# Masked single-query attention over 200 items per user with projections

A Trainium2 kernel in raw Bass, and a series of changes to it. Each change is traced through the code, then its result is given.

The kernel treats 512 users as four blocks of 128, and PE runs a loop over the blocks in which `done` is 16, 32, 48 and 64. For each block it scores the items into `ps_scores`, transposes the exponentials, weighs the values into `ps_context` (in the last block also into `ps_late`), and transposes and projects the context. VectorE builds the biased scores, repeats and places weights, and reduces `ps_context` to `context`; ScalarE computes the exponentials, places queries and weights, and stores results. GpSimd prepares constants and repeats the half of the weights, while SP loads keys into two slots and values into `value_a` and `value_b`. Every order between engines comes from semaphores, many of which rise by `ROUND` = 16 per block; the second value half of the last block is taken in pieces after the loop.

## The reference

~~~python
import numpy as np
import jax
import jax.numpy as jnp
def _softmax(x, axis=-1):
    return jax.nn.softmax(x, axis=axis)
def _gelu(x):
    return jax.nn.gelu(x, approximate=True)
def _silu(x):
    return jax.nn.silu(x)
def _sigmoid(x):
    return jax.nn.sigmoid(x)
def _layernorm(x, axis=-1, eps=1e-05):
    m = jnp.mean(x, axis=axis, keepdims=True)
    v = jnp.var(x, axis=axis, keepdims=True)
    return (x - m) / jnp.sqrt(v + eps)
def _scatter_add(tgt, idx, src, axis=0):
    return tgt.at[idx].add(src)
def _segment_sum(src, seg, n):
    return jax.ops.segment_sum(src, seg, n)
kernel_name = 'mk_rec_standalone_d1_rec_r8_fbc810'
def setup_inputs(seed: int=0):
    np.random.seed(seed)
    _w = jnp.asarray
    def _rec_inputs():
        import jax
        import jax.numpy as jnp
        _rk = jax.random.key(seed)
        r_target_key = -0.00154741 + 1.00114 * jax.random.normal(jax.random.fold_in(_rk, 1), (512, 64), jnp.float32)
        r_item_keys = -0.00010897 + 0.999902 * jax.random.normal(jax.random.fold_in(_rk, 2), (512, 200, 64), jnp.float32)
        r_item_values = 0.000157846 + 1.00013 * jax.random.normal(jax.random.fold_in(_rk, 3), (512, 200, 64), jnp.float32)
        r_mask = jax.random.randint(jax.random.fold_in(_rk, 4), (512, 200), 0, 2, jnp.int32)
        return (r_target_key, r_item_keys, r_item_values, r_mask)
    r_target_key, r_item_keys, r_item_values, r_mask = _rec_inputs()
    def _L0_rec_setup():
        import jax, jax.numpy as jnp
        import numpy as np
        B, L, D = (512, 200, 64)
        key = jax.random.key(seed)
        ks = jax.random.split(key, 7)
        target_key = jax.random.normal(ks[0], (B, D), dtype=jnp.float32)
        item_keys = jax.random.normal(ks[1], (B, L, D), dtype=jnp.float32)
        item_values = jax.random.normal(ks[2], (B, L, D), dtype=jnp.float32)
        mask = jax.random.randint(ks[3], (B, L), 0, 2, dtype=jnp.int32)
        scale = 1.0 / np.sqrt(D)
        W_target = jax.random.uniform(ks[4], (D, D), jnp.float32, -scale, scale)
        W_item = jax.random.uniform(ks[5], (D, D), jnp.float32, -scale, scale)
        W_value = jax.random.uniform(ks[6], (D, D), jnp.float32, -scale, scale)
        return {'target_key': target_key, 'item_keys': item_keys, 'item_values': item_values, 'mask': mask, 'W_target': W_target, 'W_item': W_item, 'W_value': W_value}
    _L0_rec_all = _L0_rec_setup()
    _L0_rec_in = {k: v for k, v in _L0_rec_all.items() if k in ('W_target', 'W_item', 'W_value')}
    del _L0_rec_all
    return {'r_target_key': r_target_key, 'r_item_keys': r_item_keys, 'r_item_values': r_item_values, 'r_mask': r_mask, 'L0_rec_W_target': _L0_rec_in['W_target'], 'L0_rec_W_item': _L0_rec_in['W_item'], 'L0_rec_W_value': _L0_rec_in['W_value']}
def reference(r_target_key, r_item_keys, r_item_values, r_mask, L0_rec_W_target, L0_rec_W_item, L0_rec_W_value):
    import jax
    import jax.numpy as jnp
    def _L0_rec_ref(target_key, item_keys, item_values, mask, W_target, W_item, W_value):
        import jax, jax.numpy as jnp
        import numpy as np
        B, L, D = (512, 200, 64)
        scaler = jnp.float32(D) ** 0.5
        q = target_key @ W_target.T
        k = jnp.einsum('bld,ed->ble', item_keys, W_item)
        v = jnp.einsum('bld,ed->ble', item_values, W_value)
        scores = jnp.einsum('bd,bld->bl', q, k) / scaler
        scores = scores + -100000000.0 * (1.0 - mask.astype(scores.dtype))
        w = jax.nn.softmax(scores, axis=1)
        return jnp.einsum('bl,bld->bd', w, v)
    y = _L0_rec_ref(r_target_key, r_item_keys, r_item_values, r_mask, L0_rec_W_target, L0_rec_W_item, L0_rec_W_value)
    return y
_drawn_inputs = setup_inputs
def setup_inputs(seed=0):
    import zlib
    import numpy as np
    out = dict(_drawn_inputs(seed))
    spreads = {}
    factors = {}
    for name, (base, spread) in spreads.items():
        noise = np.random.default_rng([zlib.crc32(name.encode()), seed]).standard_normal(out[name].shape)
        drawn = base * np.exp(spread * noise) if base else spread * noise
        out[name] = jnp.asarray(drawn.astype(out[name].dtype))
    for name, factor in factors.items():
        out[name] = (out[name] * factor).astype(out[name].dtype)
    return out
~~~

## The kernel

This version passes the check below.

~~~python
from contextlib import ExitStack
import concourse.bass as bass
from concourse import mybir
ALU = mybir.AluOpType
ACT = mybir.ActivationFunctionType
F32 = mybir.dt.float32
AX_X = mybir.AxisListType.X
P = 128
GRP = 4
GU = P // GRP
NT = 2
QUADS = GU // 4
QUADS_T = QUADS // NT
OCT = 8
OCTS = GU // OCT
OCTS_T = OCTS // NT
PAIRS_T = GU // 2 // NT
FULL = 128
HALF = 64
EIGHTH = 8
REPS = P // EIGHTH
PITCH_Q = GU + 4
PITCH_O = GU + OCT
PITCH_OH = GU + 2 * OCT
PITCH_P = GU + 2
LATE = GU // NT
MASKED = 1.0e8
ROUND = 16
def masked_attention_kernel(nc, first, keys, values_a, values_b, out):
    B, D = out.shape
    L = FULL + HALF + EIGHTH
    NBLK = B // P
    VB = 2 * D
    OB = OCT * D
    QB = 2 * L
    KCOLS = QUADS_T * GRP * QB
    W_TARGET = KCOLS
    W_ITEM = W_TARGET + D
    TARGETS = W_ITEM + D
    W_VALUE = TARGETS + B // 2
    MASK = W_VALUE + D
    FIRST = MASK + NBLK * L
    assert tuple(first.shape) == (P, FIRST)
    assert 2 * D == P and B == 4 * P
    A_HALF = OB
    A_FULL = A_HALF + GRP * OB
    A_COLS = A_FULL + OCTS_T * GRP * OB
    B_FULL = GRP * OB
    B_COLS = B_FULL + OCTS_T * GRP * OB
    CUTS = (0, 5, 7, PAIRS_T)
    out_blocks = out.rearrange("(n u) d -> n u d", u=P)
    with ExitStack() as ctx:
        def sb(name, shape, dt=F32):
            return ctx.enter_context(nc.sbuf_tensor(name, shape, dt))
        def psum(name, shape):
            return ctx.enter_context(nc.psum_tensor(name, shape, F32))
        def sem(name):
            return ctx.enter_context(nc.semaphore(name))
        key_room = sb("key_room", [P, KCOLS + FIRST])
        first_tile = key_room[:, KCOLS:]
        key_slot = (key_room[:, KCOLS:2 * KCOLS], key_room[:, 0:KCOLS])
        w_target = first_tile[:, W_TARGET:W_ITEM]
        w_item = first_tile[:, W_ITEM:TARGETS]
        targets = first_tile[:, TARGETS:W_VALUE]
        w_value_twice = first_tile[:, W_VALUE:MASK]
        mask = first_tile[:, MASK:FIRST].bitcast(mybir.dt.int32)
        value_a = sb("value_a", [P, A_COLS])
        value_b = sb("value_b", [P, B_COLS])
        w_both = sb("w_both", [P, 2 * D])
        mask_bias = sb("mask_bias", [P, NBLK, L])
        ident = sb("ident", [P, P])
        own_parity = sb("own_parity", [P, P // 2, 2])
        own_octet = sb("own_octet", [P, GRP, NT, OCTS_T, OCT])
        place_in_quad = sb("place_in_quad", [P, 4])
        in_pair = sb("in_pair", [P, 2])
        in_octet = sb("in_octet", [P, OCT])
        sta_query = sb("sta_query", [P, GRP, QUADS, PITCH_Q])
        sta_full = sb("sta_full", [P, GRP, OCTS, PITCH_O])
        sta_half = sb("sta_half", [P, GRP, NT, PITCH_OH])
        sta_eighth = sb("sta_eighth", [P, P])
        late_full = sb("late_full", [P, GRP, LATE + PAIRS_T * PITCH_P])
        second_biased = sb("second_biased", [P, L])
        biased = sb("biased", [P, L])
        neg_max = sb("neg_max", [P, 1])
        expd = sb("expd", [P, L])
        half_twice = sb("half_twice", [P, 2, HALF])
        eighth_again = sb("eighth_again", [P, REPS, EIGHTH])
        exp_sum = sb("exp_sum", [P, NBLK])
        inv_sum = sb("inv_sum", [P, NBLK])
        context_slots = sb("context_slots", [P, OCT, D])
        context = sb("context", [P, D])
        context_late = sb("context_late", [P, 2, D])
        context_t = sb("context_t", [P, P])
        result = sb("result", [P, NBLK, D])
        ps_query = [psum(f"ps_query{h}", [P, B // 2]) for h in range(2)]
        ps_scores = psum("ps_scores", [P, 512])
        ps_turn_full = psum("ps_turn_full", [P, 512])
        ps_turn_rest = psum("ps_turn_rest", [P, 512])
        ps_context = psum("ps_context", [P, 512])
        ps_late = psum("ps_late", [P, 512])
        ps_small = psum("ps_small", [P, 512])
        ps_full_t = ps_turn_full[:, 0:P]
        ps_half_t = ps_turn_rest[:, 0:P]
        ps_eighth_t = ps_turn_rest[:, P:2 * P]
        ps_w_both = ps_small[:, 256:256 + 2 * D]
        ps_context_t = ps_small[:, 0:P]
        ps_project = ps_small[:, P:P + D]
        s_key = [sem(f"s_key{s}") for s in range(NT)]
        s_value = [sem(f"s_value{s}") for s in range(NT)]
        s_value_piece = [sem(f"s_value_piece{c}") for c in range(len(CUTS))]
        s_key_used = sem("s_key_used")
        s_value_used = sem("s_value_used")
        s_fill = sem("s_fill")
        s_ident = sem("s_ident")
        s_parity = sem("s_parity")
        s_own = sem("s_own")
        s_places = sem("s_places")
        s_query_zero = sem("s_query_zero")
        s_full_zero = sem("s_full_zero")
        s_half_zero = sem("s_half_zero")
        s_late_zero = sem("s_late_zero")
        s_both = sem("s_both")
        s_both_copied = sem("s_both_copied")
        s_query = sem("s_query")
        s_sta_query = sem("s_sta_query")
        s_mask_bias = sem("s_mask_bias")
        s_second = sem("s_second")
        s_biased = sem("s_biased")
        s_neg_max = sem("s_neg_max")
        s_exp = sem("s_exp")
        s_half_twice = sem("s_half_twice")
        s_eighth_again = sem("s_eighth_again")
        s_inv_sum = sem("s_inv_sum")
        s_turn_full = sem("s_turn_full")
        s_turn_rest = sem("s_turn_rest")
        s_sta_full = sem("s_sta_full")
        s_sta_rest = sem("s_sta_rest")
        s_late_done = sem("s_late_done")
        s_late_full = sem("s_late_full")
        s_slots = sem("s_slots")
        s_context = sem("s_context")
        s_context_late = sem("s_context_late")
        s_context_t = sem("s_context_t")
        s_context_t_copied = sem("s_context_t_copied")
        s_project = sem("s_project")
        s_result = sem("s_result")
        s_stored = sem("s_stored")
        block = ctx.enter_context(nc.Block())
        @block.sync
        def _(sp):
            for n in range(NBLK):
                for s in range(NT):
                    if n > 0:
                        sp.wait_ge(s_key_used, NT * (n - 1) + s + 1)
                    if n == 0 and s == 0:
                        sp.dma_start(first_tile, first).then_inc(s_key[s], 16)
                    else:
                        sp.dma_start(key_slot[s], keys[n * NT + s - 1]).then_inc(s_key[s], 16)
                if n > 0:
                    sp.wait_ge(s_value_used, NT * (n - 1) + 1)
                sp.dma_start(value_a[:], values_a[n]).then_inc(s_value[0], 16)
                if n > 0:
                    sp.wait_ge(s_value_used, NT * n)
                if n < NBLK - 1:
                    sp.dma_start(value_b[:], values_b[n]).then_inc(s_value[1], 16)
                else:
                    begin = 0
                    for c, cut in enumerate(CUTS):
                        end = B_FULL + cut * GRP * VB
                        sp.dma_start(value_b[:, begin:end], values_b[n][:, begin:end]).then_inc(s_value_piece[c], 16)
                        begin = end
        @block.gpsimd
        def _(pool):
            nc.gpsimd.memset(ident[:], 0.0).then_inc(s_fill, 1)
            pool.wait_ge(s_fill, 1)
            nc.gpsimd.affine_select(out=ident[:], in_=ident[:], compare_op=ALU.not_equal, fill=1.0, base=0,
                                    pattern=[[-1, P]], channel_multiplier=1).then_inc(s_ident, 1)
            nc.gpsimd.memset(sta_full[:], 0.0).then_inc(s_full_zero, 1)
            nc.gpsimd.memset(sta_half[:], 0.0).then_inc(s_half_zero, 1)
            nc.gpsimd.memset(own_octet[:], 1.0).then_inc(s_fill, 1)
            pool.wait_ge(s_fill, 2)
            def keep_rows(tile, columns, first_row, done):
                base, pattern = first_row
                nc.gpsimd.affine_select(out=columns, in_=columns, compare_op=ALU.is_ge, fill=0.0, base=-base,
                                        pattern=[[-step, count] for step, count in pattern],
                                        channel_multiplier=1).then_inc(s_fill, 1)
                pool.wait_ge(s_fill, done)
                nc.gpsimd.affine_select(out=columns, in_=columns, compare_op=ALU.is_ge, fill=0.0,
                                        base=base + EIGHTH - 1, pattern=[[step, count] for step, count in pattern],
                                        channel_multiplier=-1).then_inc(s_own, 1)
            octet_rows = [[OCTS_T * EIGHTH, GRP], [EIGHTH, OCTS_T], [0, OCT]]
            keep_rows(own_octet, own_octet[:, :, 0], (0, octet_rows), 3)
            keep_rows(own_octet, own_octet[:, :, 1], (HALF, octet_rows), 4)
            nc.gpsimd.memset(late_full[:], 0.0).then_inc(s_late_zero, 1)
            for n in range(NBLK):
                pool.wait_ge(s_exp, ROUND * (n + 1))
                if n > 0:
                    pool.wait_ge(s_turn_rest, n)
                nc.gpsimd.tensor_copy(half_twice[:], expd[:, FULL:FULL + HALF].unsqueeze(1).to_broadcast([P, 2, HALF])) \
                    .then_inc(s_half_twice, ROUND)
        @block.scalar
        def _(act):
            act.wait_ge(s_both, 2)
            nc.scalar.mul(w_both[:], ps_w_both, float(D) ** -0.5).then_inc(s_both_copied, 1)
            def place_odd_queries(n):
                if n == 0:
                    act.wait_ge(s_query_zero, 1)
                    act.wait_ge(s_query, 1)
                else:
                    act.wait_ge(s_query, 1)
                    act.wait_ge(s_key_used, NT * n)
                users = ps_query[n // 2][D:P, n % 2 * P:(n % 2 + 1) * P].rearrange("p (g i b e) -> p g i b e", g=GRP, b=2, e=2)
                nc.scalar.copy(sta_query[D:P, :, :, 1:4:2], users[:, :, :, :, 1]).then_inc(s_sta_query, ROUND // 2)
            def exponentials(n):
                act.wait_ge(s_neg_max, n + 1)
                if n > 0:
                    act.wait_ge(s_turn_full, n)
                    act.wait_ge(s_half_twice, ROUND * n)
                    act.wait_ge(s_eighth_again, ROUND * n)
                nc.scalar.activation(expd[:], biased[:], ACT.Exp, bias=neg_max[:, 0:1], scale=1.0,
                                     accum_out=exp_sum[:, n:n + 1]).then_inc(s_exp, ROUND)
            def place_full(n):
                if n == 0:
                    act.wait_ge(s_full_zero, 1)
                act.wait_ge(s_turn_full, n + 1)
                nc.scalar.copy(sta_full[:, :, :, 0:OCT], ps_full_t.rearrange("p (g o x) -> p g o x", g=GRP, x=OCT)) \
                    .then_inc(s_sta_full, ROUND)
            def place_late_full():
                act.wait_ge(s_late_zero, 1)
                nc.scalar.copy(
                    late_full[:, :, LATE:].rearrange("p g (i c) -> p g i c", c=PITCH_P)[:, :, :, 0:2],
                    ps_full_t.rearrange("p (g s i e) -> p g s i e", g=GRP, s=NT, e=2)[:, :, 1]).then_inc(s_late_full, 1)
            def copy_context_t(n):
                act.wait_ge(s_context_t, n + 1)
                if n > 0:
                    act.wait_ge(s_project, n)
                nc.scalar.copy(context_t[0:D, :], ps_context_t[0:D, :]).then_inc(s_context_t_copied, ROUND)
            def finish(n):
                act.wait_ge(s_project, n + 1)
                act.wait_ge(s_inv_sum, n + 1)
                nc.scalar.activation(result[:, n, :], ps_project, ACT.Copy, scale=inv_sum[:, n:n + 1]) \
                    .then_inc(s_result, 1)
                act.wait_ge(s_result, n + 1)
                act.dma_start(out_blocks[n], result[:, n, :]).then_inc(s_stored, 16)
            place_odd_queries(0)
            for n in range(NBLK - 1):
                exponentials(n)
                place_full(n)
                place_odd_queries(n + 1)
                copy_context_t(n)
                finish(n)
            exponentials(NBLK - 1)
            place_full(NBLK - 1)
            place_late_full()
            finish(NBLK - 1)
            act.wait_ge(s_stored, 16 * NBLK)
        @block.vector
        def _(dve):
            nc.vector.memset(sta_query[:], 0.0).then_inc(s_query_zero, 1)
            for e in range(2):
                nc.vector.memset(own_parity[e * D:(e + 1) * D, :, e], 1.0).then_inc(s_parity, 1)
                nc.vector.memset(own_parity[e * D:(e + 1) * D, :, 1 - e], 0.0).then_inc(s_parity, 1)
            dve.wait_ge(s_ident, 1)
            nc.vector.tensor_reduce(place_in_quad[:], ident[:].rearrange("p (q c) -> p c q", c=4), AX_X, ALU.add) \
                .then_inc(s_places, 1)
            nc.vector.tensor_reduce(in_octet[:], ident[:].rearrange("p (o x) -> p x o", x=OCT), AX_X, ALU.add) \
                .then_inc(s_places, 1)
            dve.wait_ge(s_places, 2)
            nc.vector.tensor_reduce(in_pair[:], place_in_quad[:].rearrange("p (b e) -> p b e", e=2), AX_X, ALU.add) \
                .then_inc(s_places, 1)
            def place_even_queries(n):
                if n == 0:
                    dve.wait_ge(s_query_zero, 1)
                    dve.wait_ge(s_query, 1)
                else:
                    dve.wait_ge(s_query, 1)
                    dve.wait_ge(s_key_used, NT * n)
                users = ps_query[n // 2][0:D, n % 2 * P:(n % 2 + 1) * P].rearrange("p (g i b e) -> p g i b e", g=GRP, b=2, e=2)
                nc.vector.tensor_copy(sta_query[0:D, :, :, 0:4:2], users[:, :, :, :, 0]).then_inc(s_sta_query, ROUND // 2)
            def shift(n):
                dve.wait_ge(s_key_used, NT * (n + 1))
                if n == 0:
                    dve.wait_ge(s_mask_bias, 1)
                    dve.wait_ge(s_places, 3)
                else:
                    dve.wait_ge(s_exp, ROUND * n)
                nc.vector.scalar_tensor_tensor(second_biased[:], ps_scores[:, L:2 * L], in_pair[:, 1:2],
                                               mask_bias[:, n, :], ALU.mult, ALU.add).then_inc(s_second, 1)
                dve.wait_ge(s_second, n + 1)
                nc.vector.scalar_tensor_tensor(biased[:], ps_scores[:, 0:L], in_pair[:, 0:1],
                                               second_biased[:], ALU.mult, ALU.add).then_inc(s_biased, 1)
                dve.wait_ge(s_biased, n + 1)
                nc.vector.tensor_reduce(neg_max[:], biased[:], AX_X, ALU.max, negate=True).then_inc(s_neg_max, 1)
            def repeat_eighth(n):
                dve.wait_ge(s_exp, ROUND * (n + 1))
                if n > 0:
                    dve.wait_ge(s_turn_rest, n)
                nc.vector.tensor_copy(eighth_again[:],
                                      expd[:, FULL + HALF:L].unsqueeze(1).to_broadcast([P, REPS, EIGHTH])) \
                    .then_inc(s_eighth_again, ROUND)
            def place_rest(n):
                if n == 0:
                    dve.wait_ge(s_half_zero, 1)
                    dve.wait_ge(s_own, 2)
                dve.wait_ge(s_turn_rest, n + 1)
                halves = ps_half_t.rearrange("p (g s o x) -> p g s o x", g=GRP, s=NT, x=OCT)
                nc.vector.tensor_copy(sta_half[0:HALF, :, :, 0:OCT], halves[0:HALF, :, :, 0]) \
                    .then_inc(s_sta_rest, ROUND // 4)
                nc.vector.tensor_copy(sta_half[HALF:P, :, :, OCT:2 * OCT], halves[HALF:P, :, :, 1]) \
                    .then_inc(s_sta_rest, ROUND // 4)
                nc.vector.tensor_tensor(sta_eighth[:], ps_eighth_t, own_octet[:].rearrange("p g s o x -> p (g s o x)"),
                                        ALU.mult).then_inc(s_sta_rest, ROUND // 2)
            def invert_sum(n):
                dve.wait_ge(s_exp, ROUND * (n + 1))
                nc.vector.reciprocal(inv_sum[:, n:n + 1], exp_sum[:, n:n + 1]).then_inc(s_inv_sum, 1)
            def take_context(n):
                dve.wait_ge(s_value_used, NT * (n + 1))
                if n > 0:
                    dve.wait_ge(s_context, ROUND * n)
                    dve.wait_ge(s_context_t, n)
                nc.vector.tensor_tensor(context_slots[:], ps_context[:].rearrange("p (x d) -> p x d", x=OCT),
                                        in_octet[:].unsqueeze(2).to_broadcast([P, OCT, D]), ALU.mult) \
                    .then_inc(s_slots, 1)
                dve.wait_ge(s_slots, n + 1)
                nc.vector.tensor_reduce(context[:], context_slots[:].rearrange("p x d -> p d x"), AX_X, ALU.add) \
                    .then_inc(s_context, ROUND)
            def add_late():
                dve.wait_ge(s_context, ROUND * NBLK)
                dve.wait_ge(s_late_done, 1)
                nc.vector.tensor_tensor(context_late[:], ps_late[:, 0:VB].rearrange("p (e d) -> p e d", e=2),
                                        context[:].unsqueeze(1).to_broadcast([P, 2, D]), ALU.add) \
                    .then_inc(s_context_late, 1)
            def keep_own_late():
                dve.wait_ge(s_parity, 4)
                dve.wait_ge(s_project, NBLK - 1)
                dve.wait_ge(s_context_t, NBLK)
                nc.vector.tensor_tensor(context_t[:], ps_context_t, own_parity[:].rearrange("p i e -> p (i e)"),
                                        ALU.mult).then_inc(s_context_t_copied, ROUND)
            place_even_queries(0)
            dve.wait_ge(s_key[0], 16)
            nc.vector.tensor_scalar(mask_bias[:].rearrange("p n l -> p (n l)"), mask, -1.0, MASKED, ALU.add, ALU.mult).then_inc(s_mask_bias, 1)
            for n in range(NBLK):
                shift(n)
                repeat_eighth(n)
                place_rest(n)
                invert_sum(n)
                if n < NBLK - 1:
                    place_even_queries(n + 1)
                take_context(n)
            add_late()
            keep_own_late()
        @block.tensor
        def _(pe):
            pe.wait_ge(s_key[0], 16)
            for h in range(2):
                rows = slice(h * D, (h + 1) * D)
                nc.tensor.matmul(ps_w_both[rows, :], w_target[rows, :],
                                 w_item[rows, :].unsqueeze(1).to_broadcast([D, 2, D]),
                                 start=True, stop=True).then_inc(s_both, 1)
            pe.wait_ge(s_both_copied, 1)
            for h in range(2):
                rows = slice(h * D, (h + 1) * D)
                last = nc.tensor.matmul(ps_query[h][:], w_both[rows, :], targets[rows, :], start=True, stop=True)
            last.then_inc(s_query, 1)
            def window(sta, g, i):
                return sta[:, g].rearrange("p i c -> p (i c)")[:, i * GU:(i + 1) * GU]
            def score(done):
                for s in range(NT):
                    pe.wait_ge(s_key[s], done)
                    if s == 0:
                        pe.wait_ge(s_sta_query, done)
                    for k in range(QUADS_T):
                        for g in range(GRP):
                            c = (k * GRP + g) * QB
                            last = nc.tensor.matmul(
                                ps_scores[g * GU:(g + 1) * GU, 0:QB], window(sta_query, g, s * QUADS_T + k),
                                key_slot[s][:, c:c + QB], start=s == 0 and k == 0,
                                stop=s == NT - 1 and k == QUADS_T - 1)
                    last.then_inc(s_key_used, 1)
            def turn_weights(done):
                pe.wait_ge(s_exp, done)
                nc.tensor.transpose(ps_full_t, expd[:, 0:FULL], ident[:]).then_inc(s_turn_full, 1)
                pe.wait_ge(s_half_twice, done)
                nc.tensor.transpose(ps_half_t, half_twice[:].rearrange("p r l -> p (r l)"), ident[:])
                pe.wait_ge(s_eighth_again, done)
                nc.tensor.transpose(ps_eighth_t, eighth_again[:].rearrange("p r l -> p (r l)"), ident[:]) \
                    .then_inc(s_turn_rest, 1)
            def weigh_a(done):
                pe.wait_ge(s_value[0], done)
                pe.wait_ge(s_sta_full, done)
                for k in range(OCTS_T):
                    for g in range(GRP):
                        c = A_FULL + (k * GRP + g) * OB
                        nc.tensor.matmul(ps_context[g * GU:(g + 1) * GU, :], window(sta_full, g, k),
                                         value_a[:, c:c + OB], start=k == 0, stop=False)
                pe.wait_ge(s_sta_rest, done)
                nc.tensor.matmul(ps_context[:], sta_eighth[:], value_a[:, 0:OB], start=False, stop=False)
                for g in range(GRP):
                    c = A_HALF + g * OB
                    last = nc.tensor.matmul(ps_context[g * GU:(g + 1) * GU, :], window(sta_half, g, 0),
                                            value_a[:, c:c + OB], start=False, stop=False)
                last.then_inc(s_value_used, 1)
            def weigh_b(done):
                pe.wait_ge(s_value[1], done)
                for g in range(GRP):
                    c = g * OB
                    nc.tensor.matmul(ps_context[g * GU:(g + 1) * GU, :], window(sta_half, g, 1),
                                     value_b[:, c:c + OB], start=False, stop=False)
                for k in range(OCTS_T):
                    for g in range(GRP):
                        c = B_FULL + (k * GRP + g) * OB
                        last = nc.tensor.matmul(ps_context[g * GU:(g + 1) * GU, :], window(sta_full, g, OCTS_T + k),
                                                value_b[:, c:c + OB], start=False, stop=k == OCTS_T - 1)
                last.then_inc(s_value_used, 1)
            def turn_context(done):
                pe.wait_ge(s_ident, 1)
                pe.wait_ge(s_context, done)
                nc.tensor.transpose(ps_context_t[0:D, :], context[:], ident[:]).then_inc(s_context_t, 1)
            def project(done, rows):
                pe.wait_ge(s_context_t_copied, done)
                nc.tensor.matmul(ps_project, context_t[0:rows, :], w_value_twice[0:rows, :], start=True, stop=True) \
                    .then_inc(s_project, 1)
            def weigh_late():
                pe.wait_ge(s_value_piece[0], 16)
                for g in range(GRP):
                    c = g * OB
                    last = nc.tensor.matmul(ps_context[g * GU:(g + 1) * GU, :], window(sta_half, g, 1),
                                            value_b[:, c:c + OB], start=False, stop=True)
                last.then_inc(s_value_used, 1)
                pe.wait_ge(s_late_full, 1)
                for k in range(PAIRS_T):
                    if k in CUTS:
                        pe.wait_ge(s_value_piece[CUTS.index(k) + 1], 16)
                    for g in range(GRP):
                        c = B_FULL + (k * GRP + g) * VB
                        last = nc.tensor.matmul(ps_late[g * GU:(g + 1) * GU, 0:VB], late_full[:, g, k * GU:(k + 1) * GU],
                                                value_b[:, c:c + VB], start=k == 0, stop=k == PAIRS_T - 1)
                last.then_inc(s_late_done, 1)
            def turn_context_late():
                pe.wait_ge(s_context_late, 1)
                nc.tensor.transpose(ps_context_t, context_late[:].rearrange("p e d -> p (e d)"), ident[:]) \
                    .then_inc(s_context_t, 1)
            with nc.Fori(ROUND, ROUND * (NBLK + 1), ROUND, engines=[mybir.EngineType.PE]) as done:
                score(done)
                turn_weights(done)
                weigh_a(done)
                with pe.If(done < ROUND * NBLK):
                    weigh_b(done)
                    turn_context(done)
                    project(done, D)
            weigh_late()
            turn_context_late()
            project(ROUND * NBLK, P)
def kernel(**inputs):
    import numpy as np
    import concourse.bacc as bacc
    from concourse.bass_utils import run_bass_kernel_spmd
    target, mask = np.asarray(inputs["r_target_key"]), np.asarray(inputs["r_mask"])
    B, L = mask.shape
    D = target.shape[1]
    NBLK = B // P
    tiles = NBLK * NT
    k = np.asarray(inputs["r_item_keys"]).reshape(NBLK, GRP, NT, QUADS_T, 2, 2, L, D)
    k = k.transpose(0, 2, 5, 7, 3, 1, 4, 6).reshape(tiles, P, QUADS_T * GRP * 2 * L)
    v = np.asarray(inputs["r_item_values"]).reshape(NBLK, GRP, NT, OCTS_T, OCT, L, D)
    full = v[..., 0:FULL, :].transpose(0, 2, 5, 3, 1, 4, 6).reshape(NBLK, NT, FULL, OCTS_T * GRP * OCT * D)
    half = v[..., FULL:FULL + HALF, :].transpose(0, 2, 3, 5, 1, 4, 6).reshape(NBLK, NT, P, GRP * OCT * D)
    eighth = v[..., FULL + HALF:L, :].transpose(0, 2, 1, 3, 5, 4, 6).reshape(NBLK, NT, HALF, OCT * D)
    late = v[NBLK - 1, :, 1].reshape(GRP, PAIRS_T, 2, L, D)
    late_full = late[..., 0:FULL, :].transpose(3, 1, 0, 2, 4).reshape(FULL, PAIRS_T * GRP * 2 * D)
    eighth = eighth.reshape(NBLK, P, OCT * D)
    full_b = full[:, 1].copy()
    full_b[NBLK - 1] = late_full
    values_b = np.concatenate([half[:, 1], full_b], axis=2)
    halves = np.split(np.asarray(target).T, 2, axis=1)
    small = np.concatenate([
        np.concatenate([inputs["L0_rec_W_target"], inputs["L0_rec_W_item"], half_targets,
                        np.asarray(inputs["L0_rec_W_value"]).T], axis=1) for half_targets in halves], axis=0)
    mask_rows = np.ascontiguousarray(mask.reshape(NBLK, P, L).transpose(1, 0, 2).reshape(P, NBLK * L))
    small = np.concatenate([small, mask_rows.view(np.float32)], axis=1)
    arrays = {
        "first": np.concatenate([k[0], small], axis=1),
        "keys": k[1:],
        "values_a": np.concatenate([eighth, half[:, 0], full[:, 0]], axis=2),
        "values_b": values_b,
    }
    arrays = {name: np.ascontiguousarray(a) for name, a in arrays.items()}
    nc = bacc.Bacc("TRN2", target_bir_lowering=False, num_devices=1)
    args = [nc.dram_tensor(name, a.shape, mybir.dt.from_np(a.dtype), kind="ExternalInput").ap()
            for name, a in arrays.items()]
    out = nc.dram_tensor("out", target.shape, F32, kind="ExternalOutput").ap()
    masked_attention_kernel(nc, *args, out)
    r = run_bass_kernel_spmd(nc, [arrays], core_ids=[0])
    return r.results[0]["out"]
~~~

## The check

Each version is built for the chip and then run in the instruction-level simulator with its race detector on. The run must end, and the outputs must be finite and agree with the reference within bounds. A version can fail by a data race (a PSUM bank conflict among them), a semaphore race, a deadlock, NaN or inf, wrong values, a read of memory that it has not written, or a refusal by the build. The simulator fills memory that was never written with NaN and refuses most reads of bytes that still belong to an earlier tile.

## Change 1, to the kernel above

This one passes the check and is taken as given; some later changes start from it.

~~~diff
--- before.py
+++ after.py
@@ -106,6 +106,7 @@
         ps_context_t = ps_small[:, 0:P]
         ps_project = ps_small[:, P:P + D]
         s_key = [sem(f"s_key{s}") for s in range(NT)]
+        s_octet_piece = [sem(f"s_octet_piece{k}") for k in range(OCTS_T)]
         s_value = [sem(f"s_value{s}") for s in range(NT)]
         s_value_piece = [sem(f"s_value_piece{c}") for c in range(len(CUTS))]
         s_key_used = sem("s_key_used")
@@ -148,7 +149,7 @@
         block = ctx.enter_context(nc.Block())
         @block.sync
         def _(sp):
-            for n in range(NBLK):
+            def load_keys(n):
                 for s in range(NT):
                     if n > 0:
                         sp.wait_ge(s_key_used, NT * (n - 1) + s + 1)
@@ -156,9 +157,18 @@
                         sp.dma_start(first_tile, first).then_inc(s_key[s], 16)
                     else:
                         sp.dma_start(key_slot[s], keys[n * NT + s - 1]).then_inc(s_key[s], 16)
+            def load_values_a(n):
                 if n > 0:
                     sp.wait_ge(s_value_used, NT * (n - 1) + 1)
-                sp.dma_start(value_a[:], values_a[n]).then_inc(s_value[0], 16)
+                if n < NBLK - 1:
+                    sp.dma_start(value_a[:], values_a[n]).then_inc(s_value[0], 16)
+                else:
+                    for k in range(OCTS_T):
+                        begin = A_FULL + k * GRP * OB
+                        end = begin + GRP * OB
+                        sp.dma_start(value_a[:, begin:end], values_a[n][:, begin:end]).then_inc(s_octet_piece[k], 16)
+                    sp.dma_start(value_a[:, 0:A_FULL], values_a[n][:, 0:A_FULL]).then_inc(s_value[0], 16)
+            def load_values_b(n):
                 if n > 0:
                     sp.wait_ge(s_value_used, NT * n)
                 if n < NBLK - 1:
@@ -169,6 +179,12 @@
                         end = B_FULL + cut * GRP * VB
                         sp.dma_start(value_b[:, begin:end], values_b[n][:, begin:end]).then_inc(s_value_piece[c], 16)
                         begin = end
+            for n in range(NBLK):
+                load_keys(n)
+                if n > 0:
+                    load_values_b(n - 1)
+                load_values_a(n)
+            load_values_b(NBLK - 1)
         @block.gpsimd
         def _(pool):
             nc.gpsimd.memset(ident[:], 0.0).then_inc(s_fill, 1)
@@ -243,15 +259,16 @@
                 act.wait_ge(s_result, n + 1)
                 act.dma_start(out_blocks[n], result[:, n, :]).then_inc(s_stored, 16)
             place_odd_queries(0)
-            for n in range(NBLK - 1):
+            for n in range(NBLK):
                 exponentials(n)
+                if n < NBLK - 1:
+                    place_odd_queries(n + 1)
                 place_full(n)
-                place_odd_queries(n + 1)
-                copy_context_t(n)
-                finish(n)
-            exponentials(NBLK - 1)
-            place_full(NBLK - 1)
-            place_late_full()
+                if n == NBLK - 1:
+                    place_late_full()
+                if n > 0:
+                    copy_context_t(n - 1)
+                    finish(n - 1)
             finish(NBLK - 1)
             act.wait_ge(s_stored, 16 * NBLK)
         @block.vector
@@ -385,14 +402,12 @@
                 pe.wait_ge(s_eighth_again, done)
                 nc.tensor.transpose(ps_eighth_t, eighth_again[:].rearrange("p r l -> p (r l)"), ident[:]) \
                     .then_inc(s_turn_rest, 1)
-            def weigh_a(done):
-                pe.wait_ge(s_value[0], done)
-                pe.wait_ge(s_sta_full, done)
-                for k in range(OCTS_T):
-                    for g in range(GRP):
-                        c = A_FULL + (k * GRP + g) * OB
-                        nc.tensor.matmul(ps_context[g * GU:(g + 1) * GU, :], window(sta_full, g, k),
-                                         value_a[:, c:c + OB], start=k == 0, stop=False)
+            def weigh_octets(k):
+                for g in range(GRP):
+                    c = A_FULL + (k * GRP + g) * OB
+                    nc.tensor.matmul(ps_context[g * GU:(g + 1) * GU, :], window(sta_full, g, k),
+                                     value_a[:, c:c + OB], start=k == 0, stop=False)
+            def weigh_a_rest(done):
                 pe.wait_ge(s_sta_rest, done)
                 nc.tensor.matmul(ps_context[:], sta_eighth[:], value_a[:, 0:OB], start=False, stop=False)
                 for g in range(GRP):
@@ -400,6 +415,19 @@
                     last = nc.tensor.matmul(ps_context[g * GU:(g + 1) * GU, :], window(sta_half, g, 0),
                                             value_a[:, c:c + OB], start=False, stop=False)
                 last.then_inc(s_value_used, 1)
+            def weigh_a(done):
+                pe.wait_ge(s_value[0], done)
+                pe.wait_ge(s_sta_full, done)
+                for k in range(OCTS_T):
+                    weigh_octets(k)
+                weigh_a_rest(done)
+            def weigh_a_pieces():
+                pe.wait_ge(s_sta_full, ROUND * NBLK)
+                for k in range(OCTS_T):
+                    pe.wait_ge(s_octet_piece[k], 16)
+                    weigh_octets(k)
+                pe.wait_ge(s_value[0], 16 * NBLK)
+                weigh_a_rest(ROUND * NBLK)
             def weigh_b(done):
                 pe.wait_ge(s_value[1], done)
                 for g in range(GRP):
@@ -438,16 +466,24 @@
                 last.then_inc(s_late_done, 1)
             def turn_context_late():
                 pe.wait_ge(s_context_late, 1)
+                pe.wait_ge(s_result, NBLK - 1)
                 nc.tensor.transpose(ps_context_t, context_late[:].rearrange("p e d -> p (e d)"), ident[:]) \
                     .then_inc(s_context_t, 1)
+            before_register = pe.alloc_register("before")
+            pe.reg_mov(before_register, 0)
             with nc.Fori(ROUND, ROUND * (NBLK + 1), ROUND, engines=[mybir.EngineType.PE]) as done:
+                before = pe.snap(before_register)
                 score(done)
+                with pe.If(done > ROUND):
+                    weigh_b(before)
                 turn_weights(done)
-                weigh_a(done)
+                with pe.If(done > ROUND):
+                    turn_context(before)
+                    project(before, D)
                 with pe.If(done < ROUND * NBLK):
-                    weigh_b(done)
-                    turn_context(done)
-                    project(done, D)
+                    weigh_a(done)
+                pe.reg_add(before_register, before_register, ROUND)
+            weigh_a_pieces()
             weigh_late()
             turn_context_late()
             project(ROUND * NBLK, P)
~~~

## Change 2, on top of change 1

~~~diff
--- before.py
+++ after.py
@@ -363,7 +363,10 @@
                 invert_sum(n)
                 if n < NBLK - 1:
                     place_even_queries(n + 1)
-                take_context(n)
+                if n > 0:
+                    take_context(n - 1)
+                place_rest(n)
+            take_context(NBLK - 1)
             add_late()
             keep_own_late()
         @block.tensor
~~~

The change has VectorE call `take_context(n - 1)` in iteration n, adds a `place_rest(n)` call after it, and takes the last context after the loop. Two things are to be checked: whether every write of `sta_half` and `sta_eighth` is ordered against the matmuls that read them, and whether the count that `s_sta_rest` reaches per block agrees with the `done` awaited in `weigh_a_rest`.

The call of `place_rest(n)` after `repeat_eighth(n)` stays, so iteration n runs `place_rest(n)` twice. In iteration 0 the second call waits for `s_half_zero` 1, `s_own` 2 and `s_turn_rest` 1, all already passed in the first call. Between the calls stand only the waits on `s_exp`, `s_query` and `s_key_used`, and `take_context` is skipped. No VectorE wait names `s_sta_rest`.

So the second copy into `sta_half[0:HALF, :, :, 0:OCT]` is not ordered after the first copy's write. The Trainium skill's page "VectorE: DVE Perf Modes" says the drain between two operations is no data-visibility fence. The matmuls of `weigh_a(16)`, released by the first call, are unordered against it too, but the pair of writes collides whatever PE's pace.

Each call adds 4 + 4 + 8 = 16 to `s_sta_rest`, so block 0 alone reaches 32. The `s_sta_rest` wait in `weigh_a_rest(32)` is then met without `place_rest(1)`. That fault belongs to block 1; the race on `sta_half` stands in block 0.

Verdict: it fails with a data race.

Result: the version failed with a data race.

~~~text
RaceCondition: Single-core race (core 0)
WRITE(sta_half) without proper synchronization with prior op WRITE(sta_half) which is DVE instruction #15, but this WRITE is only synchronized with DVE instructions through #14.
Prior Instruction I-217 : DVE TensorCopy out=[dt.float32@sta_half_set:[[384, 64], [48, 8], [1, 8]]] in=[dt.float32@ps_turn_rest_set:[[512, 64], [16, 8], [1, 8]]]  update:S[s_sta_rest]+=4
Current Instruction I-228 : DVE TensorCopy out=[dt.float32@sta_half_set:[[384, 64], [48, 8], [1, 8]]] in=[dt.float32@ps_turn_rest_set:[[512, 64], [16, 8], [1, 8]]]  update:S[s_sta_rest]+=4
~~~

## Change 3, to the kernel above

~~~diff
--- before.py
+++ after.py
@@ -346,7 +346,10 @@
                 invert_sum(n)
                 if n < NBLK - 1:
                     place_even_queries(n + 1)
-                take_context(n)
+                if n > 0:
+                    take_context(n - 1)
+                place_rest(n)
+            take_context(NBLK - 1)
             add_late()
             keep_own_late()
         @block.tensor
~~~

The change has VectorE call `take_context(n - 1)` in iteration n, adds a `place_rest(n)` call after it, and takes the last context after the loop. Two things are to be checked: whether `turn_context(done)` can receive its `s_context` count before PE must run the next `score`, and whether `s_sta_rest` rises by exactly one `ROUND` per block, as `weigh_a` assumes.

PE's iteration `done` = 16 comes to `turn_context(16)`, which waits for `s_context` at 16, and only `take_context` adds to `s_context`. `take_context(0)` now stands in VectorE's iteration 1, behind `shift(1)`. `shift(1)` waits for `s_key_used` at 4; `score(16)` gave 2, and the other 2 come from `score(32)`, which PE issues after `turn_context(16)`. This circle is closed, but VectorE enters it only after finishing iteration 0.

Iteration 0 contains `place_rest(0)` twice, since the earlier call stays. Each call adds 4 + 4 + 8, so `s_sta_rest` rises by 32 for the block, not by one `ROUND`. The second call waits for `s_half_zero`, `s_own` and `s_turn_rest` 1, all already met, and no VectorE wait names `s_sta_rest`.

Its first copy therefore writes `sta_half[0:HALF, :, :, 0:OCT]` with nothing ordering it after the first call's write of the same elements. That is a data race, met before the circle. Both copies carry the same `ps_half_t`, so at this pair a chip would lose nothing; it would hang in the circle.

Verdict: it fails with a data race.

Result: the version failed with a data race.

~~~text
RaceCondition: Single-core race (core 0)
WRITE(sta_half) without proper synchronization with prior op WRITE(sta_half) which is DVE instruction #15, but this WRITE is only synchronized with DVE instructions through #14.
Prior Instruction I-215 : DVE TensorCopy out=[dt.float32@sta_half_set:[[384, 64], [48, 8], [1, 8]]] in=[dt.float32@ps_turn_rest_set:[[512, 64], [16, 8], [1, 8]]]  update:S[s_sta_rest]+=4
Current Instruction I-226 : DVE TensorCopy out=[dt.float32@sta_half_set:[[384, 64], [48, 8], [1, 8]]] in=[dt.float32@ps_turn_rest_set:[[512, 64], [16, 8], [1, 8]]]  update:S[s_sta_rest]+=4
~~~

## Change 4, on top of change 1

~~~diff
--- before.py
+++ after.py
@@ -359,11 +359,13 @@
             for n in range(NBLK):
                 shift(n)
                 repeat_eighth(n)
-                place_rest(n)
                 invert_sum(n)
                 if n < NBLK - 1:
                     place_even_queries(n + 1)
-                take_context(n)
+                if n > 0:
+                    take_context(n - 1)
+                place_rest(n)
+            take_context(NBLK - 1)
             add_late()
             keep_own_late()
         @block.tensor
~~~

The change moves `place_rest(n)` to the end of the VectorE iteration, calls `take_context(n - 1)` just before it, and takes the last context after the loop. Two things are to be checked: whether `take_context(n - 1)` waits only on PE work that can finish before `weigh_a(n)` needs `s_sta_rest`, and whether `ps_turn_rest` is read by `place_rest(n)` before the next `turn_weights` overwrites it.

`take_context(n - 1)` waits for `s_value_used` at 2n, a count given by `weigh_b(before)` of block n - 1. PE runs that after block n's `score` and before its `turn_weights`. The `score` needs `place_even_queries(n)`, issued in VectorE's previous iteration. From n = 2 on, `s_context_t` at n - 1 is awaited too, and PE gave it one iteration earlier. `repeat_eighth(n)`, which `turn_weights` needs, precedes `take_context(n - 1)`. So `s_turn_rest` reaches n + 1, `place_rest(n)` runs, and `weigh_a`, or `weigh_a_pieces` for block 3, receives 16(n + 1).

The three operations of `place_rest(n)` read `ps_turn_rest` and add 4 + 4 + 8 = 16. `weigh_a_rest` waits for all of it, and PE issues the next `turn_weights` only behind that wait, so the bank has been read.

The new writes of `sta_half` follow `s_turn_rest` n + 1, whose transpose stands behind `weigh_b(before)`. By the Trainium skill's page "TensorE: Matmul & The Clock Gate" matmuls complete in program order, so the old weights have been used.

Verdict: it passes the check.

Result: the version passed the check.
